# Fused LayerNorm, 16-head attention and top-2 gated expert FFN written as five hand-synchronised engine programs

A Trainium2 kernel in raw Bass, reviewed for correctness before it was run.

## The reference

~~~python
import numpy as np
import jax
import jax.numpy as jnp
def _softmax(x, axis=-1):
    return jax.nn.softmax(x, axis=axis)
def _gelu(x):
    return jax.nn.gelu(x, approximate=True)
def _silu(x):
    return jax.nn.silu(x)
def _sigmoid(x):
    return jax.nn.sigmoid(x)
def _layernorm(x, axis=-1, eps=1e-05):
    m = jnp.mean(x, axis=axis, keepdims=True)
    v = jnp.var(x, axis=axis, keepdims=True)
    return (x - m) / jnp.sqrt(v + eps)
def _scatter_add(tgt, idx, src, axis=0):
    return tgt.at[idx].add(src)
def _segment_sum(src, seg, n):
    return jax.ops.segment_sum(src, seg, n)
kernel_name = 'mk_prb_d1_jaxref_r8_9a3f7e'
def setup_inputs(seed: int=0):
    np.random.seed(seed)
    _w = jnp.asarray
    def _L0_attn_setup():
        import jax, jax.numpy as jnp
        import numpy as np
        B, S, E, H = (4, 256, 128, 16)
        D = E // H
        def _split_heads(x):
            b, s, _ = x.shape
            return x.reshape(b, s, H, D).transpose(0, 2, 1, 3)
        key = jax.random.key(seed)
        ks = jax.random.split(key, 6)
        scale = 1.0 / np.sqrt(E)
        return {'inputs': jax.random.normal(ks[0], (B, S, E), dtype=jnp.float32), 'Wq': jax.random.normal(ks[1], (E, E), dtype=jnp.float32) * scale, 'bq': jnp.zeros((E,), dtype=jnp.float32), 'Wk': jax.random.normal(ks[2], (E, E), dtype=jnp.float32) * scale, 'bk': jnp.zeros((E,), dtype=jnp.float32), 'Wv': jax.random.normal(ks[3], (E, E), dtype=jnp.float32) * scale, 'bv': jnp.zeros((E,), dtype=jnp.float32), 'Wo': jax.random.normal(ks[4], (E, E), dtype=jnp.float32) * scale, 'bo': jnp.zeros((E,), dtype=jnp.float32)}
    _L0_attn_in = _L0_attn_setup()
    def _L0_ffn_setup():
        import jax, jax.numpy as jnp
        import numpy as np
        TOP_K = 2
        key = jax.random.key(seed)
        k0, k1, k2, k3, k4 = jax.random.split(key, 5)
        B, S, D, H, E = (4, 256, 128, 256, 8)
        x = jax.random.normal(k0, (B, S, D), dtype=jnp.float32)
        router_w = jax.random.normal(k1, (E, D), dtype=jnp.float32) * D ** (-0.5)
        w_gate = jax.random.normal(k2, (E, D, H), dtype=jnp.float32) * D ** (-0.5)
        w_up = jax.random.normal(k3, (E, D, H), dtype=jnp.float32) * D ** (-0.5)
        w_down = jax.random.normal(k4, (E, H, D), dtype=jnp.float32) * H ** (-0.5)
        return {'x': x, 'router_w': router_w, 'w_gate': w_gate, 'w_up': w_up, 'w_down': w_down}
    _L0_ffn_in = _L0_ffn_setup()
    _d = {'L0_attn_inputs': _L0_attn_in['inputs'], 'L0_attn_Wq': _L0_attn_in['Wq'], 'L0_attn_bq': _L0_attn_in['bq'], 'L0_attn_Wk': _L0_attn_in['Wk'], 'L0_attn_bk': _L0_attn_in['bk'], 'L0_attn_Wv': _L0_attn_in['Wv'], 'L0_attn_bv': _L0_attn_in['bv'], 'L0_attn_Wo': _L0_attn_in['Wo'], 'L0_attn_bo': _L0_attn_in['bo'], 'L0_ffn_router_w': _L0_ffn_in['router_w'], 'L0_ffn_w_gate': _L0_ffn_in['w_gate'], 'L0_ffn_w_up': _L0_ffn_in['w_up'], 'L0_ffn_w_down': _L0_ffn_in['w_down']}
    _x0 = _d['L0_attn_inputs']
    _d['L0_attn_inputs'] = jax.random.normal(jax.random.fold_in(jax.random.key(seed), 1), (4, 1024, 128), dtype=_x0.dtype)
    del _x0
    return _d
def reference(L0_attn_inputs, L0_attn_Wq, L0_attn_bq, L0_attn_Wk, L0_attn_bk, L0_attn_Wv, L0_attn_bv, L0_attn_Wo, L0_attn_bo, L0_ffn_router_w, L0_ffn_w_gate, L0_ffn_w_up, L0_ffn_w_down):
    def _L0_attn_ref(inputs, Wq, bq, Wk, bk, Wv, bv, Wo, bo):
        import jax, jax.numpy as jnp
        import numpy as np
        B, S, E, H = (4, 256, 128, 16)
        D = E // H
        def _split_heads(x):
            b, s, _ = x.shape
            return x.reshape(b, s, H, D).transpose(0, 2, 1, 3)
        q = _split_heads(inputs @ Wq + bq)
        k = _split_heads(inputs @ Wk + bk)
        v = _split_heads(inputs @ Wv + bv)
        inv_sqrt_d = jnp.float32(1.0) / jnp.sqrt(jnp.float32(D))
        scores = jnp.einsum('bhqd,bhkd->bhqk', q, k) * inv_sqrt_d
        weights = jax.nn.softmax(scores, axis=-1)
        attn = jnp.einsum('bhqk,bhkd->bhqd', weights, v)
        attn = attn.transpose(0, 2, 1, 3).reshape(inputs.shape[0], -1, E)
        return attn @ Wo + bo
    def _L0_ffn_ref(x, router_w, w_gate, w_up, w_down):
        import jax, jax.numpy as jnp
        import numpy as np
        TOP_K = 2
        B, S, D = x.shape
        E = router_w.shape[0]
        xt = x.reshape(-1, D)
        logits = xt @ router_w.T
        topk_vals, topk_idx = jax.lax.top_k(logits, TOP_K)
        g = jax.nn.sigmoid(topk_vals)
        g = g / (g.sum(axis=-1, keepdims=True) + 1e-10)
        out = jnp.zeros_like(xt)
        for e in range(E):
            ge = jnp.sum(jnp.where(topk_idx == e, g, jnp.zeros_like(g)), axis=-1)
            h = jax.nn.silu(xt @ w_gate[e]) * (xt @ w_up[e])
            out = out + ge[:, None] * (h @ w_down[e])
        return out.reshape(B, S, D)
    x = L0_attn_inputs
    xn = _layernorm(x, axis=-1)
    x = x + _L0_attn_ref(xn, L0_attn_Wq, L0_attn_bq, L0_attn_Wk, L0_attn_bk, L0_attn_Wv, L0_attn_bv, L0_attn_Wo, L0_attn_bo) + _L0_ffn_ref(xn, L0_ffn_router_w, L0_ffn_w_gate, L0_ffn_w_up, L0_ffn_w_down)
    return x
_drawn_inputs = setup_inputs
def setup_inputs(seed=0):
    import zlib
    import numpy as np
    out = dict(_drawn_inputs(seed))
    spreads = {'L0_attn_bq': (0.0, 0.8),
     'L0_attn_bk': (0.0, 0.8),
     'L0_attn_bv': (0.0, 0.1),
     'L0_attn_bo': (0.0, 0.1)}
    factors = {}
    for name, (base, spread) in spreads.items():
        noise = np.random.default_rng([zlib.crc32(name.encode()), seed]).standard_normal(out[name].shape)
        drawn = base * np.exp(spread * noise) if base else spread * noise
        out[name] = jnp.asarray(drawn.astype(out[name].dtype))
    for name, factor in factors.items():
        out[name] = (out[name] * factor).astype(out[name].dtype)
    return out
~~~

## The kernel

A first version; none has passed the check yet.

The kernel computes `x + attention(LN(x)) + MoE(LN(x))` for 4×1024×128 in one launch, with a program and explicit semaphores per engine. It normalises and transposes the tokens, computes V and router logits, runs all eight experts with broadcast gates, and splits Q and K into three bf16 parts so that one 72-row contraction recovers fp32 scores. Attention is pipelined over 32 half-groups. Row maxima for item n+2, the shift rows for n+1, the scores and PV for n, and the output transpose and division for n-1 overlap inside one step. A last loop projects with `Wo`, adds the FFN result and the residual, and stores.

~~~python
from contextlib import ExitStack
import numpy as np
import concourse.bass as bass
from concourse import mybir
F32 = mybir.dt.float32
BF16 = mybir.dt.bfloat16
ALU = mybir.AluOpType
ACT = mybir.ActivationFunctionType
AX = mybir.AxisListType
P = 128
B, S, E = 4, 1024, 128
H = 16
D = E // H
NE = 8
F = 256
T = B * S
NT = T // P
CH = 512
NC = T // CH
TPC = CH // P
HG = 4
NG = B * H // HG
NH = 2 * NG
KT = S // P
PARTS = 3
ROWS = PARTS * PARTS * D
SHIFT = 96
KX = SHIFT
KS = SHIFT + PARTS
NBUF = 3
SCALE = float(np.float32(1.0) / np.sqrt(np.float32(D)))
EPS = 1e-5
BIG = 1.7e38
LOADS = 16 * (PARTS + PARTS * PARTS)
def build(nc, x, Wq, bq, Wk, bk, Wv, bv, Wo, bo, router_w, w_gate, w_up, w_down, out):
    ctx = ExitStack()
    with ctx:
        ctx.enter_context(nc.allow_non_contiguous_dma(reason="bias columns"))
        def sb(name, shape, dt=F32):
            return ctx.enter_context(nc.sbuf_tensor(name, shape, dt))
        def sem(name):
            return ctx.enter_context(nc.semaphore(name))
        def dram(name, shape, dt):
            return nc.dram_tensor(name, shape, dt).ap()
        parts_dram = [dram(f"{z}_parts", [B, HG, 2, PARTS, D * HG, CH], BF16) for z in "qk"]
        gates_dram = dram("gates", [NE, T], F32)
        shift_dram = dram("shift", [2, PARTS, HG * TPC, P], BF16)
        x_ffn = sb("x_ffn", [P, T])
        x_all = x_ffn[:, :].rearrange("p (n e) -> p n e", e=E)
        xnT_attn = sb("xnT_attn", [P, T])
        attn_all = xnT_attn[:, :].rearrange("p (n q c) -> p n q c", n=NH, q=TPC)
        v_all = sb("v_all", [P, B, HG, KT, HG * D])
        w_gu = sb("w_gu", [P, 2, NE, F])
        probs = w_gu[:, :, :, :].rearrange("p a b c -> p (a b c)").rearrange(
            "p (u a h q) -> p u a h q", u=2, a=2, h=2)
        w_dn = sb("w_dn", [P, NE, F // P, E])
        wq_in, wk_in, wv, wo = (sb(n, [P, E]) for n in ("wq_in", "wk_in", "wv", "wo"))
        wqk = sb("wqk", [P, 2, E])
        bqk = sb("bqk", [P, 2])
        bq_in = sb("bq_in", [P, 1])
        bo_col = sb("bo_col", [P, 1])
        bv_row = sb("bv_row", [P, E])
        rw_in = sb("rw_in", [NE, E])
        rwT = sb("rwT", [P, NE])
        ident = sb("ident", [P, P])
        rank = sb("rank", [P, NE])
        stats = sb("stats", [P, NT, 6])
        mom = sb("mom", [P, 5, NT])
        xn = sb("xn", [P, 2, TPC, E])
        xnT_st = sb("xnT_st", [P, 2, CH])
        lg = sb("lg", [P, NT, NE])
        gm = sb("gm", [P, 8, 2, NT])
        gate_en = sb("gate_en", [P, NE, NT])
        gate_T = sb("gate_T", [P, 2, P])
        gate_bc = sb("gate_bc", [P, 4, 2, CH])
        silu = sb("silu", [P, 2, CH])
        hu = sb("hu", [P, 2, CH])
        hid = sb("hid", [P, 4, CH])
        gt = hid[:, :, :].rearrange("p a t -> p (a t)")[:, 0:6 * NT * NE].rearrange("p (k n e) -> p k n e", k=6, e=NE)
        qk_f = sb("qk_f", [P, 2, CH])
        qk_r = sb("qk_r", [P, 2, CH])
        qk_p = sb("qk_p", [P, 2, 2, PARTS, CH], BF16)
        qk_buf = sb("qk_buf", [P, NBUF, 2, 2, HG, CH], BF16)
        q_sb = [qk_buf[:, s, 0] for s in range(NBUF)]
        k_sb = [qk_buf[:, s, 1] for s in range(NBUF)]
        vx = [sb(f"vx{s}", [P, KT, HG, 32]) for s in range(NBUF)]
        mx = sb("mx", [P, 2, HG * TPC, 2])
        mneg = sb("mneg", [P, 2, HG * TPC])
        m_parts = sb("m_parts", [HG * TPC, 2, PARTS, P], BF16)
        m_rest = sb("m_rest", [HG * TPC, 2, P])
        oT = xn[:, :, :, :].rearrange("p s j e -> p s (j e)")
        recip = sb("recip", [P, 2, HG * TPC])
        late = [qk_buf[:, s].rearrange("p z a h q -> p (z a h q)").bitcast(F32) for s in range(NBUF)]
        def late_tile(s, k):
            return late[s][:, k * CH:(k + 1) * CH]
        ps = ctx.enter_context(nc.psum_tensor("ps", [P, 8, CH], F32))
        x_t = x.rearrange("b (m p) e -> p (b m) e", p=P)
        out_c = out.rearrange("b (a q p) e -> (b a) p q e", a=2, q=TPC)
        x_c = x.rearrange("b (a q p) e -> (b a) p q e", a=2, q=TPC)
        def sems(name, n=2):
            return [sem(f"{name}{k}") for k in range(n)]
        x_in, proj_in, small_in, ffn_in = sems("x_in", 4), sem("proj_in"), sem("small_in"), sem("ffn_in")
        ident_step, const_step, stat_done, mom_step = (sem(n) for n in ("ident_step", "const_step", "stat_done", "mom_step"))
        var_ready, std_ready, rw_T, rw_ready = (sem(n) for n in ("var_ready", "std_ready", "rw_T", "rw_ready"))
        xn_ready, xn_T, xnT_st_ready, xnT_ready = (sems(n) for n in ("xn_ready", "xn_T", "xnT_st_ready", "xnT_ready"))
        v_ps, v_ready = sems("v_ps"), sems("v_ready")
        gexp_in, gexp_out, gate_ready, gate_Tps = (sem(n) for n in ("gexp_in", "gexp_out", "gate_ready", "gate_Tps"))
        gate_Tsb, gate_stored, gate_in = sem("gate_Tsb"), sem("gate_stored"), sems("gate_in", 4)
        gu_ready, silu_ready, hu_ready = (sems(n) for n in ("gu_ready", "silu_ready", "hu_ready"))
        hid_ready, down_done, ffn_ready = sems("hid_ready", 4), sems("down_done", 4), sems("ffn_ready")
        qk_ps, qk_f_ready, parts_ready, split_step = sems("qk_ps"), sems("qk_f_ready"), sems("parts_ready"), sem("split_step")
        parts_stored, qk_in = sems("parts_stored"), sems("qk_in", NBUF)
        rows_const, vx_const, vx_ready = sem("rows_const"), sem("vx_const"), sem("vx_ready")
        scores_ready, exp_done, pv_done = sem("scores_ready"), sem("exp_done"), sem("pv_done")
        x_ready, max_done, mneg_ready, m_T = (sem(n) for n in ("x_ready", "max_done", "mneg_ready", "m_T"))
        m_hi, m_read, m_mid, m_rest2, m_split = (sem(n) for n in ("m_hi", "m_read", "m_mid", "m_rest2", "m_split"))
        m_stored, m_in = sem("m_stored"), sem("m_in")
        o_out, o_T, recip_ready, attn_ready = (sem(n) for n in ("o_out", "o_T", "recip_ready", "attn_ready"))
        a_staged, a_T, a_sb, a_proj, y_T_in, y_T, y_ready = (sems(n) for n in (
            "a_staged", "a_T", "a_sb", "a_proj", "y_T_in", "y_T", "y_ready"))
        x2_in, y_out = sems("x2_in"), sems("y_out")
        def group(i, c):
            return 3 * i + c // 2
        def buf(c):
            return (c // 2) % NBUF
        def turn(i, c):
            return i + c // 2 // NBUF
        def over_halves(eng, step):
            for c in range(2):
                step(0, c, c)
            with eng.Fori(0, (NH - 8) // 6) as i:
                for c in range(2, 8):
                    step(i, c, None)
            for c in range(NH - 6, NH):
                step(0, c, c)
        block = ctx.enter_context(nc.Block())
        @block.sync
        def _(sp):
            for k in range(4):
                n = NT // 4
                sp.dma_start(x_all[:, k * n:(k + 1) * n, :], x_t[:, k * n:(k + 1) * n, :]).then_inc(x_in[k], 16)
            sp.dma_start(wv[:, :], Wv).then_inc(proj_in, 16)
            sp.dma_start(wq_in[:, :], Wq).then_inc(proj_in, 16)
            sp.dma_start(wk_in[:, :], Wk).then_inc(proj_in, 16)
            sp.dma_start(wo[:, :], Wo).then_inc(proj_in, 16)
            sp.dma_start(rw_in[:, :], router_w).then_inc(small_in, 16)
            sp.dma_start(bv_row[:, :], bv.rearrange("(a e) -> a e", a=1).broadcast_to([P, E])).then_inc(small_in, 16)
            sp.dma_start(bo_col[:, :], bo.rearrange("(e a) -> e a", a=1)).then_inc(small_in, 16)
            for g in range(HG):
                for col, b_dram in ((bq_in[:, 0:1], bq), (bqk[:, 1:2], bk)):
                    for d in range(D):
                        r = g * 32 + d * HG
                        src = b_dram.rearrange("(g h d a) -> g d h a", g=HG, h=HG, a=1)[g, d]
                        sp.dma_start(col[r:r + HG, :], src).then_inc(small_in, 16)
            sp.dma_start(w_gu[:, 0, :, :], w_gate.rearrange("e d f -> d e f")).then_inc(ffn_in, 16)
            sp.dma_start(w_gu[:, 1, :, :], w_up.rearrange("e d f -> d e f")).then_inc(ffn_in, 16)
            sp.dma_start(w_dn[:, :, :, :].rearrange("p e k d -> p (e k) d"),
                         w_down.rearrange("e (k p) d -> p (e k) d", p=P)).then_inc(ffn_in, 16)
            sp.wait_ge(gate_Tsb, 1)
            sp.dma_start(gates_dram.rearrange("(k e) (n t) -> (e n) k t", k=2, t=P), gate_T[:, :, :]).then_inc(gate_stored, 16)
            sp.wait_ge(gate_stored, 16)
            def load_gates(c, r):
                sp.dma_start(gate_bc[:, r, :, :],
                             gates_dram[2 * r:2 * r + 2, bass.ds(c * CH, CH)].rearrange("(a e) t -> a e t", a=1)
                             .broadcast_to([P, 2, CH])).then_inc(gate_in[r], 16)
            def serve_chunk(i, s, more):
                c = 2 * i + s
                if more:
                    for r in range(4):
                        sp.wait_ge(hid_ready[3], 4 * c + r + 1)
                        load_gates(c + 1, r)
                for z in range(2):
                    sp.wait_ge(parts_ready[z], c + 1)
                    for k in range(PARTS):
                        sp.dma_start(parts_dram[z][bass.ds(i, 1), :, s, k].rearrange("b g r t -> (b g) r t"),
                                     qk_p[:, s, z, k, :]).then_inc(parts_stored[s], 16)
            for r in range(4):
                load_gates(0, r)
            with sp.Fori(0, NC // 2 - 1) as i:
                for s in range(2):
                    serve_chunk(i, s, True)
            serve_chunk(NC // 2 - 1, 0, True)
            serve_chunk(NC // 2 - 1, 1, False)
            for s in range(2):
                sp.wait_ge(parts_stored[s], 16 * 2 * PARTS * (NC // 2))
            def load_group(g, s):
                k_src = parts_dram[1].rearrange("b g a k (d h) t -> (b g) (k d) a (h t)", h=HG)[bass.ds(g, 1)] \
                    .rearrange("g r a t -> (g r) a t")
                for copy in range(PARTS):
                    r = copy * PARTS * D
                    sp.dma_start(k_sb[s][r:r + PARTS * D].rearrange("r a h t -> r a (h t)"), k_src).then_inc(qk_in[s], 16)
                for part in range(PARTS):
                    q_src = parts_dram[0].rearrange("b g a k (d h) t -> (b g) k d a (h t)", h=HG)[bass.ds(g, 1), part] \
                        .rearrange("g r a t -> (g r) a t")
                    for copy in range(PARTS):
                        r = (part * PARTS + copy) * D
                        sp.dma_start(q_sb[s][r:r + D].rearrange("r a h t -> r a (h t)"), q_src).then_inc(qk_in[s], 16)
            sp.wait_ge(rows_const, 3)
            for g in range(NBUF):
                load_group(g, g)
            def step(i, c, n):
                if c % 2 == 0 and c >= 2 and (n is None or n + 4 < NH):
                    sp.wait_ge(scores_ready, 32 * group(i, c))
                    load_group(group(i, c + 4), buf(c + 4))
            over_halves(sp, step)
            sp.wait_ge(attn_ready, NH)
            for s in range(2):
                sp.dma_start(late_tile(s, 3).rearrange("p (q e) -> p q e", e=E), x_c[s]).then_inc(x2_in[s], 16)
            with sp.Fori(0, NC // 2 - 1) as i:
                for s in range(2):
                    sp.wait_ge(y_ready[s], i + 1)
                    sp.dma_start(out_c[bass.ds(2 * i + s, 1)].rearrange("c p q e -> (c p) q e"),
                                 late_tile(2, s).rearrange("p (q e) -> p q e", e=E)).then_inc(y_out[s], 16)
                    sp.dma_start(late_tile(s, 3).rearrange("p (q e) -> p q e", e=E),
                                 x_c[bass.ds(2 * i + s + 2, 1)].rearrange("c p q e -> (c p) q e")).then_inc(x2_in[s], 16)
            for s in range(2):
                sp.wait_ge(y_ready[s], NC // 2)
                sp.dma_start(out_c[NC - 2 + s], late_tile(2, s).rearrange("p (q e) -> p q e", e=E)).then_inc(y_out[s], 16)
            for s in range(2):
                sp.wait_ge(y_out[s], 16 * (NC // 2))
        @block.gpsimd
        def _(pool):
            pool.memset(ident[:, :], 0.0).then_inc(ident_step, 1)
            pool.wait_ge(ident_step, 1)
            pool.affine_select(out=ident[:, :], in_=ident[:, :], compare_op=ALU.not_equal, fill=1.0, base=0,
                               pattern=[[-1, P]], channel_multiplier=1).then_inc(ident_step, 1)
            for s in range(NBUF):
                pool.memset(qk_buf[64:96, s], 0.0)
                pool.memset(qk_buf[96:128, s, 0], 0.0)
                pool.memset(qk_buf[96:128, s, 1], 1.0).then_inc(rows_const, 1)
            for s in range(NBUF):
                pool.memset(vx[s][:, :, :, D + 1:32], 0.0)
                pool.memset(vx[s][:, :, :, D:D + 1], 1.0).then_inc(vx_const, 1)
            with pool.Fori(0, NC // 2) as i:
                for s in range(2):
                    pool.wait_ge(xnT_st_ready[s], i + 1)
                    pool.tensor_copy(xnT_attn[:, bass.ds((2 * i + s) * CH, CH)], xnT_st[:, s, :]).then_inc(xnT_ready[s], 1)
            def fill_v(g, s):
                pool.tensor_copy(vx[s][:, :, :, 0:D],
                                 v_all[:, :, :, :, :].rearrange("p b g k (h d) -> p (b g) k h d", d=D)[:, bass.ds(g, 1)]
                                 .rearrange("p a k h d -> p (a k) h d")).then_inc(vx_ready, 1)
            for s in range(2):
                pool.wait_ge(v_ready[s], NC // 2)
            pool.wait_ge(vx_const, NBUF)
            for g in range(NBUF):
                fill_v(g, g)
            with pool.Fori(0, NC // 2) as i:
                for s in range(2):
                    for z in range(2):
                        m = 4 * (4 * i + 2 * s + z)
                        part = qk_p[:, s, z]
                        pool.wait_ge(qk_f_ready[z], 2 * i + s + 1)
                        pool.wait_ge(parts_stored[s], 16 * 2 * PARTS * i)
                        pool.tensor_copy(part[:, 0], qk_f[:, z]).then_inc(split_step, 1)
                        pool.wait_ge(split_step, m + 1)
                        pool.tensor_tensor(qk_r[:, 0], qk_f[:, z], part[:, 0], ALU.subtract).then_inc(split_step, 1)
                        pool.wait_ge(split_step, m + 2)
                        pool.tensor_copy(part[:, 1], qk_r[:, 0]).then_inc(split_step, 1)
                        pool.wait_ge(split_step, m + 3)
                        pool.tensor_tensor(qk_r[:, 1], qk_r[:, 0], part[:, 1], ALU.subtract).then_inc(split_step, 1)
                        pool.wait_ge(split_step, m + 4)
                        pool.tensor_copy(part[:, 2], qk_r[:, 1]).then_inc(parts_ready[z], 1)
            def shift_rows(i, c):
                n = 6 * i + c
                pool.wait_ge(m_split, n + 1)
                if c >= 1:
                    pool.wait_ge(m_in, 16 * n)
                pool.dma_start(shift_dram[c % 2].rearrange("k a t -> a k t"), m_parts[:, c % 2]).then_inc(m_stored, 16)
                pool.wait_ge(m_stored, 16 * n + 16)
                pool.dma_start(q_sb[buf(c)][SHIFT:SHIFT + PARTS, c % 2].rearrange("r h q -> r (h q)"),
                               shift_dram[c % 2].rearrange("k a t -> k (a t)")).then_inc(m_in, 16)
            pool.wait_ge(qk_in[0], LOADS)
            shift_rows(0, 0)
            def step(i, c, n):
                if c % 2 == 0 and c >= 2 and (n is None or n + 4 < NH):
                    pool.wait_ge(pv_done, 16 * group(i, c))
                    fill_v(group(i, c + 4), buf(c + 4))
                if n is None or n + 1 < NH:
                    shift_rows(i, c + 1)
            over_halves(pool, step)
        @block.scalar
        def _(act):
            act.wait_ge(var_ready, 1)
            act.activation(mom[:, 4, :], mom[:, 3, :], ACT.Sqrt).then_inc(std_ready, 1)
            act.wait_ge(rw_T, 1)
            act.activation(rwT[:, :], ps[:, 6, 0:NE], ACT.Copy).then_inc(rw_ready, 1)
            with act.Fori(0, NC // 2) as i:
                for s in range(2):
                    act.wait_ge(xn_T[s], i + 1)
                    act.wait_ge(v_ps[s], i)
                    act.wait_ge(xnT_ready[s], i)
                    act.activation(xnT_st[:, s, :], ps[:, s, :], ACT.Copy).then_inc(xnT_st_ready[s], 1)
            act.wait_ge(gexp_in, 1)
            act.activation(gm[:, 2], gm[:, 1], ACT.Exp).then_inc(gexp_out, 1)
            act.wait_ge(gate_Tps, 1)
            act.activation(gate_T[:, :, :], ps[:, 6, 0:2 * P].rearrange("p (k t) -> p k t", k=2), ACT.Copy).then_inc(gate_Tsb, 1)
            with act.Fori(0, NC // 2) as i:
                for s in range(2):
                    c = 2 * i + s
                    for j in range(16):
                        k = j % 2
                        act.wait_ge(gu_ready[k], 8 * c + j // 2 + 1)
                        act.wait_ge(hu_ready[k], 8 * c + j // 2)
                        act.activation(silu[:, k, :], ps[:, k, :], ACT.Silu).then_inc(silu_ready[k], 1)
                    for z in range(2):
                        act.wait_ge(qk_ps[z], c + 1)
                        act.wait_ge(parts_ready[z], c)
                        act.activation(qk_f[:, z, :], ps[:, 6 + z, :], ACT.Identity, bias=bqk[:, z:z + 1],
                                       scale=SCALE if z == 0 else 1.0).then_inc(qk_f_ready[z], 1)
                    act.wait_ge(down_done[3], 4 * c + 4)
                    act.activation(x_ffn[:, bass.ds(c * CH, CH)], ps[:, 4 + s, :], ACT.Copy).then_inc(ffn_ready[s], 1)
            def step(i, c, n):
                for kt in range(KT):
                    u = 8 * (6 * i + c) + kt
                    for pair in range(2):
                        act.wait_ge(scores_ready, 2 * u + pair + 1)
                        if pair == 0 and (n is None or u >= 2):
                            act.wait_ge(pv_done, u - 1)
                        act.activation(probs[:, kt % 2, pair], ps[:, 2 * pair:2 * pair + 2, :], ACT.Exp).then_inc(exp_done, 1)
                    if kt == 0 and (n is None or n >= 1):
                        evacuate(i, c - 1, n is None or n >= 3)
            def evacuate(i, c, reused):
                n = 6 * i + c
                act.wait_ge(pv_done, 8 * n + 8)
                if reused:
                    act.wait_ge(o_T, n - 1)
                act.activation(oT[:, c % 2, :], ps[:, 6, :], ACT.Copy).then_inc(o_out, 1)
            over_halves(act, step)
            evacuate(0, NH - 1, True)
            with act.Fori(0, NC // 2) as i:
                for s in range(2):
                    act.wait_ge(a_T[s], i + 1)
                    act.wait_ge(a_proj[s], i)
                    act.activation(late_tile(s, 1), ps[:, s, :], ACT.Copy).then_inc(a_sb[s], 1)
        @block.vector
        def _(dve):
            step_no = [0]
            def then(ins):
                step_no[0] += 1
                ins.then_inc(mom_step, 1)
                dve.wait_ge(mom_step, step_no[0])
            dve.memset(rank[:, :], 0.0).then_inc(const_step, 1)
            dve.wait_ge(const_step, 1)
            for e in range(NE):
                dve.memset(rank[:, e:e + 1], float(NE - e)).then_inc(const_step, 1)
            for k in range(4):
                dve.wait_ge(x_in[k], 16)
                with dve.Fori(k * NT // 4, (k + 1) * NT // 4) as n:
                    dve.bn_stats(stats[:, bass.ds(n, 1), :].rearrange("p a s -> p (a s)"),
                                 x_all[:, bass.ds(n, 1), :].rearrange("p a e -> p (a e)")).then_inc(stat_done, 1)
            dve.wait_ge(stat_done, NT)
            mean_e, m2_e, mean_o, m2_o = (stats[:, :, k] for k in (1, 2, 4, 5))
            then(dve.tensor_tensor(mom[:, 0, :], mean_e, mean_o, ALU.add))
            then(dve.tensor_scalar(mom[:, 0, :], mom[:, 0, :], 0.5, None, ALU.mult))
            then(dve.tensor_tensor(mom[:, 1, :], mean_e, mean_o, ALU.subtract))
            then(dve.scalar_tensor_tensor(mom[:, 1, :], mom[:, 1, :], 0.25, mom[:, 1, :], ALU.mult, ALU.mult))
            then(dve.tensor_tensor(mom[:, 2, :], m2_e, m2_o, ALU.add))
            then(dve.scalar_tensor_tensor(mom[:, 2, :], mom[:, 2, :], 1.0 / E, mom[:, 1, :], ALU.mult, ALU.add))
            dve.tensor_scalar(mom[:, 3, :], mom[:, 2, :], EPS, None, ALU.add).then_inc(var_ready, 1)
            dve.wait_ge(std_ready, 1)
            then(dve.reciprocal(mom[:, 1, :], mom[:, 4, :]))
            dve.wait_ge(proj_in, 64)
            for z, w in enumerate((wq_in, wk_in)):
                dve.tensor_copy(wqk[:, z, :].rearrange("p (g d h) -> p g d h", g=HG, d=D),
                                w[:, :].rearrange("p (g h d) -> p g d h", g=HG, h=HG)).then_inc(const_step, 1)
            dve.wait_ge(small_in, 16 * (3 + 2 * HG * D))
            dve.tensor_scalar(bqk[:, 0:1], bq_in[:, :], SCALE, None, ALU.mult).then_inc(const_step, 1)
            with dve.Fori(0, NC // 2) as i:
                for s in range(2):
                    dve.wait_ge(xn_T[s], i)
                    for j in range(TPC):
                        n = (2 * i + s) * TPC + j
                        ins = dve.tensor_scalar(xn[:, s, j, :], x_all[:, bass.ds(n, 1), :].rearrange("p a e -> p (a e)"),
                                                mom[:, 0, bass.ds(n, 1)], mom[:, 1, bass.ds(n, 1)],
                                                ALU.subtract, ALU.mult)
                    ins.then_inc(xn_ready[s], 1)
                for s in range(2):
                    c = 2 * i + s
                    dve.wait_ge(v_ps[s], i + 1)
                    dve.tensor_copy(lg[:, bass.ds(c * TPC, TPC), :],
                                    ps[:, 4 + s, 0:TPC * NE].rearrange("p (j e) -> p j e", e=NE))
                    dve.tensor_tensor(v_all[:, bass.ds(i, 1), :, s * TPC:(s + 1) * TPC, :]
                                      .rearrange("p b g k c -> p (b k) g c"),
                                      ps[:, 2 + s, :].rearrange("p (k g c) -> p k g c", k=TPC, g=HG),
                                      bv_row[:, :].rearrange("p (a g c) -> p a g c", a=1, g=HG)
                                      .broadcast_to([P, TPC, HG, HG * D]), ALU.add).then_inc(v_ready[s], 1)
            for s in range(2):
                dve.wait_ge(v_ready[s], NC // 2)
            dve.wait_ge(const_step, NE + 1)
            rank_bc = rank[:, :].rearrange("p (a e) -> p a e", a=1).broadcast_to([P, NT, NE])
            def bc(v):
                return v.rearrange("p (n a) -> p n a", a=1).broadcast_to([P, NT, NE])
            def largest(logits, k):
                then(dve.tensor_reduce(gm[:, 0, k, :], logits, AX.X, ALU.max))
                then(dve.tensor_tensor(gt[:, 0], logits, bc(gm[:, 0, k, :]), ALU.is_equal))
                then(dve.tensor_tensor(gt[:, 0], gt[:, 0], rank_bc, ALU.mult))
                then(dve.tensor_reduce(gm[:, 7, k, :], gt[:, 0], AX.X, ALU.max))
                then(dve.tensor_tensor(gt[:, 1 + k], rank_bc, bc(gm[:, 7, k, :]), ALU.is_equal))
            largest(lg[:, :, :], 0)
            then(dve.tensor_scalar(gt[:, 3], gt[:, 1], -2.0 * BIG, BIG, ALU.mult, ALU.add))
            then(dve.tensor_tensor(gt[:, 3], gt[:, 3], lg[:, :, :], ALU.min))
            largest(gt[:, 3], 1)
            dve.tensor_scalar(gm[:, 1], gm[:, 0], -1.0, 80.0, ALU.mult, ALU.min).then_inc(gexp_in, 1)
            dve.wait_ge(gexp_out, 1)
            then(dve.tensor_scalar(gm[:, 3], gm[:, 2], 1.0, None, ALU.add))
            then(dve.reciprocal(gm[:, 4], gm[:, 3]))
            then(dve.tensor_tensor(gm[:, 5, 0, :], gm[:, 4, 0, :], gm[:, 4, 1, :], ALU.add))
            then(dve.tensor_scalar(gm[:, 5, 0, :], gm[:, 5, 0, :], 1e-10, None, ALU.add))
            then(dve.reciprocal(gm[:, 5, 1, :], gm[:, 5, 0, :]))
            for k in range(2):
                then(dve.tensor_tensor(gm[:, 6, k, :], gm[:, 4, k, :], gm[:, 5, 1, :], ALU.mult))
            for k in range(2):
                then(dve.tensor_tensor(gt[:, 4 + k], gt[:, 1 + k], bc(gm[:, 6, k, :]), ALU.mult))
            dve.tensor_tensor(gate_en[:, :, :].rearrange("p e n -> p n e"), gt[:, 4], gt[:, 5], ALU.add).then_inc(gate_ready, 1)
            with dve.Fori(0, NC // 2) as i:
                for s in range(2):
                    c = 2 * i + s
                    for j in range(16):
                        k, r, e = j % 2, j // 4, (j // 2) % 2
                        dve.wait_ge(silu_ready[k], 8 * c + j // 2 + 1)
                        dve.tensor_tensor(hu[:, k, :], silu[:, k, :], ps[:, 2 + k, :], ALU.mult).then_inc(hu_ready[k], 1)
                        if j % 4 == 0:
                            dve.wait_ge(gate_in[r], 16 * c + 16)
                        dve.wait_ge(hu_ready[k], 8 * c + j // 2 + 1)
                        dve.wait_ge(down_done[j % 4], 4 * c + j // 4)
                        dve.tensor_tensor(hid[:, j % 4, :], hu[:, k, :], gate_bc[:, r, e, :], ALU.mult).then_inc(hid_ready[j % 4], 1)
            def maxima(i, c, kt):
                n = 6 * i + c
                for j in range(4 * kt, 4 * kt + 4):
                    dve.wait_ge(x_ready, 32 * n + j + 1)
                    dve.tensor_reduce(mx[:, c % 2, j // 2, j % 2:j % 2 + 1], ps[:, 4 + j % 2, :], AX.X, ALU.max).then_inc(max_done, 1)
            def negate(i, c, reused):
                n = 6 * i + c
                dve.wait_ge(max_done, 32 * n + 32)
                if reused:
                    dve.wait_ge(m_T, n - 1)
                dve.tensor_reduce(mneg[:, c % 2, :], mx[:, c % 2, :, :], AX.X, ALU.max, negate=True).then_inc(mneg_ready, 1)
            def split_max(i, c, reused):
                n, k = 6 * i + c, c % 2
                src = ps[0:HG * TPC, 7, 0:P]
                dve.wait_ge(m_T, n + 1)
                if reused:
                    dve.wait_ge(m_stored, 16 * n - 16)
                dve.tensor_copy(m_parts[:, k, 0], src).then_inc(m_hi, 1)
                dve.wait_ge(m_hi, n + 1)
                dve.tensor_tensor(m_rest[:, 0], src, m_parts[:, k, 0], ALU.subtract).then_inc(m_read, 1)
                dve.wait_ge(m_read, n + 1)
                dve.tensor_copy(m_parts[:, k, 1], m_rest[:, 0]).then_inc(m_mid, 1)
                dve.wait_ge(m_mid, n + 1)
                dve.tensor_tensor(m_rest[:, 1], m_rest[:, 0], m_parts[:, k, 1], ALU.subtract).then_inc(m_rest2, 1)
                dve.wait_ge(m_rest2, n + 1)
                dve.tensor_copy(m_parts[:, k, 2], m_rest[:, 1]).then_inc(m_split, 1)
            def divide(i, c):
                n = 6 * i + c
                o = ps[:, 7, :].rearrange("p (a c) -> p a c", c=32)
                dve.wait_ge(o_T, n + 1)
                dve.reciprocal(recip[:, c % 2, :], o[:, :, D:D + 1].rearrange("p a c -> p (a c)")).then_inc(recip_ready, 1)
                dve.wait_ge(recip_ready, n + 1)
                dve.tensor_tensor(attn_all[:, bass.ds(n, 1), :, :].rearrange("p n q (h d) -> p (n q h) d", d=D),
                                  o[:, :, 0:D],
                                  recip[:, c % 2, :].rearrange("p (a c) -> p a c", c=1).broadcast_to([P, HG * TPC, D]),
                                  ALU.mult).then_inc(attn_ready, 1)
            for c in range(2):
                for kt in range(KT):
                    maxima(0, c, kt)
                negate(0, c, False)
            split_max(0, 0, False)
            def step(i, c, n):
                for kt in range(KT):
                    if n is None or n + 2 < NH:
                        maxima(i, c + 2, kt)
                    if kt == 3 and (n is None or n + 1 < NH):
                        split_max(i, c + 1, n is None or n >= 1)
                    if kt == 6 and (n is None or n >= 1):
                        divide(i, c - 1)
                if n is None or n + 2 < NH:
                    negate(i, c + 2, True)
            over_halves(dve, step)
            divide(0, NH - 1)
            dve.wait_ge(attn_ready, NH)
            with dve.Fori(0, NC // 2) as i:
                for s in range(2):
                    dve.wait_ge(a_T[s], i)
                    for q in range(TPC):
                        ins = dve.tensor_copy(late_tile(s, 0)[:, q * E:(q + 1) * E].rearrange("p (g c) -> p g c", g=HG),
                                              xnT_attn[:, :].rearrange("p (b g a q c) -> p b a q g c", b=B, g=HG, a=2, q=TPC)
                                              [:, bass.ds(i, 1), s, q].rearrange("p b g c -> p (b g) c"))
                    ins.then_inc(a_staged[s], 1)
                for s in range(2):
                    dve.wait_ge(a_proj[s], i + 1)
                    dve.wait_ge(y_T[s], i)
                    dve.scalar_tensor_tensor(late_tile(s, 2), ps[:, 2 + s, :], bo_col[:, 0:1],
                                             x_ffn[:, bass.ds((2 * i + s) * CH, CH)], ALU.add, ALU.add).then_inc(y_T_in[s], 1)
                for s in range(2):
                    dve.wait_ge(y_T[s], i + 1)
                    dve.wait_ge(x2_in[s], 16 * i + 16)
                    dve.wait_ge(y_out[s], 16 * i)
                    dve.tensor_tensor(late_tile(2, s), ps[:, 4 + s, :], late_tile(s, 3), ALU.add).then_inc(y_ready[s], 1)
        @block.tensor
        def _(pe):
            pe.wait_ge(ident_step, 2)
            pe.wait_ge(small_in, 16 * (3 + 2 * HG * D))
            pe.transpose(ps[:, 6, 0:NE], rw_in[:, :], ident[0:NE, 0:NE]).then_inc(rw_T, 1)
            pe.wait_ge(rw_ready, 1)
            pe.wait_ge(proj_in, 64)
            with pe.Fori(0, NC // 2) as i:
                for s in range(2):
                    pe.wait_ge(xn_ready[s], i + 1)
                    pe.wait_ge(xnT_st_ready[s], i)
                    for j in range(TPC):
                        mm = pe.transpose(ps[:, s, j * P:(j + 1) * P], xn[:, s, j, :], ident[:, :])
                    mm.then_inc(xn_T[s], 1)
                for s in range(2):
                    pe.wait_ge(xnT_st_ready[s], i + 1)
                    pe.wait_ge(v_ready[s], i)
                    for j in range(TPC):
                        tok = xnT_st[:, s, j * P:(j + 1) * P]
                        pe.matmul(ps[:, 4 + s, j * NE:(j + 1) * NE], tok, rwT[:, :], start=True, stop=True)
                        mm = pe.matmul(ps[:, 2 + s, j * E:(j + 1) * E], tok, wv[:, :], start=True, stop=True)
                    mm.then_inc(v_ps[s], 1)
            pe.wait_ge(gate_ready, 1)
            for k in range(2):
                mm = pe.transpose(ps[:, 6, k * P:(k + 1) * P],
                                  gate_en[:, 4 * k:4 * k + 4, :].rearrange("p e n -> p (e n)"), ident[:, :])
            mm.then_inc(gate_Tps, 1)
            pe.wait_ge(gate_Tsb, 1)
            pe.wait_ge(ffn_in, 48)
            pe.wait_ge(const_step, NE + 4)
            for s in range(2):
                pe.wait_ge(xnT_ready[s], NC // 2)
            with pe.Fori(0, NC // 2) as i:
                for s in range(2):
                    c = 2 * i + s
                    tokens = xnT_attn[:, bass.ds(c * CH, CH)]
                    def down(j):
                        pe.wait_ge(hid_ready[j % 4], 4 * c + j // 4 + 1)
                        if j == 0:
                            pe.wait_ge(ffn_ready[s], i)
                        pe.matmul(ps[:, 4 + s, :], w_dn[:, j // 2, j % 2, :], hid[:, j % 4, :],
                                  start=(j == 0), stop=(j == 15)).then_inc(down_done[j % 4], 1)
                    def project(z):
                        pe.wait_ge(qk_f_ready[z], c)
                        pe.matmul(ps[:, 6 + z, :], wqk[:, z, :], tokens, start=True, stop=True).then_inc(qk_ps[z], 1)
                    for j in range(16):
                        k, e, f = j % 2, j // 2, (j % 2) * P
                        pe.wait_ge(hu_ready[k], 8 * c + j // 2)
                        pe.matmul(ps[:, k, :], w_gu[:, 0, e, f:f + P], tokens, start=True, stop=True)
                        pe.matmul(ps[:, 2 + k, :], w_gu[:, 1, e, f:f + P], tokens, start=True, stop=True).then_inc(gu_ready[k], 1)
                        if j >= 2:
                            down(j - 2)
                    project(0)
                    down(14)
                    project(1)
                    down(15)
            for s in range(2):
                pe.wait_ge(ffn_ready[s], NC // 2)
                pe.wait_ge(qk_f_ready[s], NC)
            pe.wait_ge(rows_const, NBUF)
            def maxima(i, c, kt):
                n, s = 6 * i + c, buf(c)
                if kt == 0 and c % 2 == 0:
                    pe.wait_ge(qk_in[s], LOADS * (turn(i, c) + 1))
                for j in range(4 * kt, 4 * kt + 4):
                    h, q, half = j // 8, j // 2 % TPC, j % 2
                    if c >= 1 or j >= 2:
                        pe.wait_ge(max_done, 32 * n + j - 1)
                    pe.matmul(ps[:, 4 + half, :], q_sb[s][0:KX, c % 2, h, q * P:(q + 1) * P], k_sb[s][0:KX, half, h, :],
                              start=True, stop=True).then_inc(x_ready, 1)
            def turn_max(i, c, first):
                n = 6 * i + c
                pe.wait_ge(mneg_ready, n + 1)
                if not first:
                    pe.wait_ge(attn_ready, n - 2)
                pe.transpose(ps[0:HG * TPC, 7, 0:P], mneg[:, c % 2, :], ident[:, :]).then_inc(m_T, 1)
            def turn_output(i, c):
                n = 6 * i + c
                pe.wait_ge(o_out, n + 1)
                pe.wait_ge(m_read, min(n + 3, NH) if type(n) is int else n + 3)
                for q in range(TPC):
                    mm = pe.transpose(ps[:, 7, q * P:(q + 1) * P], oT[:, c % 2, q * P:(q + 1) * P], ident[:, :])
                mm.then_inc(o_T, 1)
            def scores(i, c, kt, first):
                n, s = 6 * i + c, buf(c)
                u = 8 * n + kt
                if kt == 0:
                    pe.wait_ge(m_in, 16 * n + 16)
                for pair in range(2):
                    if not first:
                        pe.wait_ge(exp_done, 2 * u + pair - 1)
                    for h in (2 * pair, 2 * pair + 1):
                        mm = pe.matmul(ps[:, h, :], k_sb[s][0:KS, kt // 4, h, kt % 4 * P:(kt % 4 + 1) * P],
                                       q_sb[s][0:KS, c % 2, h, :], start=True, stop=True)
                    mm.then_inc(scores_ready, 1)
            def weigh(i, c, kt):
                n, s = 6 * i + c, buf(c)
                pe.wait_ge(exp_done, 2 * (8 * n + kt) + 2)
                if kt == 0:
                    if c >= 1:
                        pe.wait_ge(o_out, n)
                    if c % 2 == 0:
                        pe.wait_ge(vx_ready, group(i, c) + 1)
                for h in range(HG):
                    mm = pe.matmul(ps[32 * h:32 * h + 32, 6, :], vx[s][:, kt, h, :], probs[:, kt % 2, h // 2, h % 2, :],
                                   start=(kt == 0), stop=(kt == KT - 1))
                mm.then_inc(pv_done, 1)
            for c in range(2):
                for kt in range(KT):
                    maxima(0, c, kt)
            turn_max(0, 0, True)
            def step(i, c, n):
                for kt in range(KT):
                    scores(i, c, kt, n == 0 and kt == 0)
                    if kt >= 1:
                        weigh(i, c, kt - 1)
                    elif n is None or n >= 1:
                        weigh(i, c - 1, KT - 1)
                    if n is None or n + 2 < NH:
                        maxima(i, c + 2, kt)
                    if kt == 2 and (n is None or n + 1 < NH):
                        turn_max(i, c + 1, n is not None and n < 2)
                    if kt == 5 and (n is None or n >= 1):
                        turn_output(i, c - 1)
            over_halves(pe, step)
            weigh(0, NH - 1, KT - 1)
            turn_output(0, NH - 1)
            with pe.Fori(0, NC // 2) as i:
                for s in range(2):
                    pe.wait_ge(a_staged[s], i + 1)
                    pe.wait_ge(a_sb[s], i)
                    for q in range(TPC):
                        mm = pe.transpose(ps[:, s, q * P:(q + 1) * P], late_tile(s, 0)[:, q * P:(q + 1) * P], ident[:, :])
                    mm.then_inc(a_T[s], 1)
                for s in range(2):
                    pe.wait_ge(a_sb[s], i + 1)
                    pe.wait_ge(y_T_in[s], i)
                    pe.matmul(ps[:, 2 + s, :], wo[:, :], late_tile(s, 1), start=True, stop=True).then_inc(a_proj[s], 1)
                for s in range(2):
                    pe.wait_ge(y_T_in[s], i + 1)
                    pe.wait_ge(y_ready[s], i)
                    for q in range(TPC):
                        mm = pe.transpose(ps[:, 4 + s, q * P:(q + 1) * P], late_tile(s, 2)[:, q * P:(q + 1) * P], ident[:, :])
                    mm.then_inc(y_T[s], 1)
_INS = ["L0_attn_inputs", "L0_attn_Wq", "L0_attn_bq", "L0_attn_Wk", "L0_attn_bk", "L0_attn_Wv", "L0_attn_bv",
        "L0_attn_Wo", "L0_attn_bo", "L0_ffn_router_w", "L0_ffn_w_gate", "L0_ffn_w_up", "L0_ffn_w_down"]
def kernel(**inputs):
    import concourse.bacc as bacc
    from concourse.bass_utils import run_bass_kernel_spmd
    nc = bacc.Bacc("TRN2", target_bir_lowering=False, num_devices=1)
    arrays, args = {}, []
    for name in _INS:
        a = np.ascontiguousarray(inputs[name])
        arrays[name] = a
        args.append(nc.dram_tensor(name, a.shape, mybir.dt.from_np(a.dtype), kind="ExternalInput").ap())
    y = nc.dram_tensor("y", (B, S, E), F32, kind="ExternalOutput").ap()
    build(nc, *args, y)
    return run_bass_kernel_spmd(nc, [arrays], core_ids=[0]).results[0]["y"]
~~~

## The check

The check is the build for the chip, then a run in the instruction-level simulator with its race detector on. The run must end, and the outputs must be finite and agree with the reference within bounds. The ways it can end:

A. it passes
B. a data race: two accesses to the same memory (SBUF, PSUM or DRAM) that nothing orders, a PSUM bank conflict among them
C. a semaphore race: a wait that different increments can meet, or an increment or clear that is not ordered with a wait and can change what the wait sees
D. deadlock or hang: instructions wait on each other for ever, whether the build finds the cycle, the simulator stops, or the run times out
E. NaN or inf turns up in an output or on the way
F. wrong values: finite, but they differ from the reference by more than the check allows
G. a read of memory that was never written or still holds another tile's data, or an access out of bounds
H. the build refuses the kernel: no space, an operand or instruction that the hardware rules do not allow, or a check of the builder such as low-precision accumulation
I. the chip stops the program with an error

## The review, before the run

**Capacity.** The SBUF tensors sum to about 210,900 bytes per partition against roughly 212,990 usable, so they fit narrowly. About 104 semaphores are declared.

**LayerNorm, V, router.** `xn` waits `xn_T[s] >= i`. `xnT_st` waits both `v_ps` and `xnT_ready`. Banks 2–5 wait `v_ready`. The statistics and top-2 chains wait after each step through `then`. `rank` breaks ties toward the lowest index, and `-2.0 * BIG` stays finite. Safe.

**FFN.** `hu_ready[k]` rises 8 per chunk and `hid_ready`/`down_done` 4 per chunk, which matches the waits. `load_gates(c + 1, r)` follows the last reader of that slot. `parts_stored[s]` gains 96 per turn, as waited. Safe.

**Q/K layout.** Row `(part*3+copy)*8+d` meets K part `copy`, so all nine products occur. Rows 72–95 are zeroed. Rows 96–98 hold the shift in Q and ones in K. `LOADS` = 192 matches 12 transfers. Reloading waits `scores_ready >= 32*G`, which frees group G-1. Safe.

**Builder doubt.** The parts store pairs a DRAM view `[4,32,512]` with an SBUF view `[128,512]`. The element counts agree but the shapes do not. Every other transfer matches shapes.

**Attention, banks 0–6.** Scores wait `exp_done >= 2u+pair-1`. `probs` waits `pv_done >= u-1`. Maxima wait `max_done >= 32n+j-1`. Bank 6 waits `o_out >= n`. `oT`, `mneg` and `m_parts` each wait on the use two items earlier. The loop and tail indices cover n = 0…31 once. No wait cycle was found.

**Bank 7.** It carries two things: the transposed maxima (`turn_max`, read by `split_max`) and the transposed output (`turn_output`, read by `divide`). The PE order in step n is `turn_max(n+1)` at kt 2, then `turn_output(n-1)` at kt 5.

- `turn_max(n+1)` against `split_max(n)`: the `m_in` wait in `scores` covers it.
- `turn_max(n+1)` against `divide(n-2)`: `pe.wait_ge(attn_ready, n - 2)`, evaluated for n+1, requires n-1 divisions. Covered.
- `turn_output(n-1)` against `split_max(n+1)`: the `m_read` wait covers it.
- `turn_output(n-1)` against `divide(n-2)`: `turn_output` has no `attn_ready` wait of its own. The one made by `turn_max` earlier in the same step covers it.

That cover ends with the tail. In step 31 the guard `n + 1 < NH` is 32 < 32, so `turn_max` is skipped. `turn_output(30)` then waits only `o_out >= 31` and `m_read >= min(33, 32) = 32`.

- The `m_read` increment comes from `split_max(31)`, at kt 3 of DVE's step 30. `divide(29)` follows it at kt 6.
- `o_out` comes from ACT, whose `evacuate(30)` waits only `pv_done` and `o_T >= 29`.
- The last `attn_ready` wait on PE was `turn_max(31)`, for 29, which covers divisions 0–28.
- After `divide(29)`, DVE signals only `recip_ready` and `attn_ready` until the final loop, and PE waits on neither again.

The bank 7 reads of `divide(29)` are therefore unordered with the transposes of `turn_output(30)`. The same holds for `divide(30)` against the final `turn_output(0, NH - 1)`. That call waits `o_out >= 32` and `m_read >= 32`, and its `evacuate` waits `o_T >= 30`.

In time the reads probably finish much earlier, since several score and PV tiles lie between, so the values would likely be right. A detector that follows ordering still has a DVE read and a PE write on the same bank and partitions with no path. The Trainium skill's PSUM page asks for semaphore guards by bank and quadrant, and here there is none.

**Final loop.** The aliased `late` tiles start after `attn_ready >= NH`. Each buffer waits for its last reader, and `x2_in` and `y_out` counts match. Safe.

Least trusted: the guards of `turn_output` in the last two items.

A 0.12, B 0.64, C 0.03, D 0.03, E 0.01, F 0.04, G 0.02, H 0.10, I 0.01

Forecast: B.

## The result

The version failed with a data race.

~~~text
RaceCondition: Serialization hazard (Pool instruction with Q7 core 4 writing SBUF partitions 64-79 then Pool instruction with Q7 core 0 writing SBUF partitions 64-79): the earlier instruction is Pool instruction #7 and engine Pool is only synchronized with Pool instructions through #5 when the current instruction issues; two Q7 cores both reading, or both writing, the same 16 SBUF partitions at the same time can corrupt data and hang the Pool engine (seen on trn2 hardware). Make the Pool engine wait for the earlier instruction's completion before it issues the current one.
Earlier instruction:
I-486 :  PL TensorScalarAffineSelect out=[dt.float32@ident_set:[[128, 128], [1, 128]]] in=[R[Pool_val_1065353216_487], dt.float32@ident_set:[[128, 128], [1, 128]]] base=0 pattern=[[-1, 128]] channel_multiplier=1 compare_op=AluOpType.not_equal fill_value=nan  update:S[ident_step]++1
Current instruction:
I-489 :  PL Memset out=[dt.bfloat16@qk_buf_set+1572864:[[24576, 32], [1, 8192]]] mode=Const constant=0 
~~~

## The repair

A later version passed the same check. Against the failing version:

~~~diff
--- before.py
+++ after.py
@@ -64,6 +64,7 @@
         rwT = sb("rwT", [P, NE])
         ident = sb("ident", [P, P])
         rank = sb("rank", [P, NE])
+        zero = sb("zero", [P, 1])
         stats = sb("stats", [P, NT, 6])
         mom = sb("mom", [P, 5, NT])
         xn = sb("xn", [P, 2, TPC, E])
@@ -195,13 +196,24 @@
                     for copy in range(PARTS):
                         r = (part * PARTS + copy) * D
                         sp.dma_start(q_sb[s][r:r + D].rearrange("r a h t -> r a (h t)"), q_src).then_inc(qk_in[s], 16)
-            sp.wait_ge(rows_const, 3)
+            sp.wait_ge(rows_const, 4 * NBUF)
             for g in range(NBUF):
                 load_group(g, g)
+            def shift_rows(i, c):
+                n = 6 * i + c
+                sp.wait_ge(m_split, n + 1)
+                sp.dma_start(shift_dram[c % 2].rearrange("k a t -> a k t"), m_parts[:, c % 2]).then_inc(m_stored, 16)
+                sp.wait_ge(m_stored, 16 * n + 16)
+                sp.dma_start(q_sb[buf(c)][SHIFT:SHIFT + PARTS, c % 2].rearrange("r h q -> r (h q)"),
+                               shift_dram[c % 2].rearrange("k a t -> k (a t)")).then_inc(m_in, 16)
+            sp.wait_ge(qk_in[0], LOADS)
+            shift_rows(0, 0)
             def step(i, c, n):
                 if c % 2 == 0 and c >= 2 and (n is None or n + 4 < NH):
                     sp.wait_ge(scores_ready, 32 * group(i, c))
                     load_group(group(i, c + 4), buf(c + 4))
+                if n is None or n + 1 < NH:
+                    shift_rows(i, c + 1)
             over_halves(sp, step)
             sp.wait_ge(attn_ready, NH)
             for s in range(2):
@@ -221,24 +233,37 @@
         @block.gpsimd
         def _(pool):
             pool.memset(ident[:, :], 0.0).then_inc(ident_step, 1)
-            pool.wait_ge(ident_step, 1)
+            pool.memset(zero[:, :], 0.0).then_inc(ident_step, 1)
+            pool.wait_ge(ident_step, 2)
             pool.affine_select(out=ident[:, :], in_=ident[:, :], compare_op=ALU.not_equal, fill=1.0, base=0,
                                pattern=[[-1, P]], channel_multiplier=1).then_inc(ident_step, 1)
+            pool.wait_ge(ident_step, 3)
+            def copy(to, of, shape):
+                zero_bc = zero[:, :] if len(shape) == 1 else zero[:, :].rearrange("p (a b) -> p a b", a=1) \
+                    if len(shape) == 2 else zero[:, :].rearrange("p (a b c) -> p a b c", a=1, b=1)
+                return pool.tensor_tensor(to, of, zero_bc.broadcast_to([P, *shape]), ALU.add)
+            with pool.Fori(0, NC // 2) as i:
+                for s in range(2):
+                    pool.wait_ge(xnT_st_ready[s], i + 1)
+                    copy(xnT_attn[:, bass.ds((2 * i + s) * CH, CH)], xnT_st[:, s, :], [CH]).then_inc(xnT_ready[s], 1)
+            def fill_v(g, s):
+                copy(vx[s][:, :, :, 0:D],
+                                 v_all[:, :, :, :, :].rearrange("p b g k (h d) -> p (b g) k h d", d=D)[:, bass.ds(g, 1)]
+                     .rearrange("p a k h d -> p (a k) h d"), [KT, HG, D]).then_inc(vx_ready, 1)
+            for s in range(2):
+                pool.wait_ge(xnT_ready[s], NC // 2)
+            steps = 0
             for s in range(NBUF):
-                pool.memset(qk_buf[64:96, s], 0.0)
-                pool.memset(qk_buf[96:128, s, 0], 0.0)
-                pool.memset(qk_buf[96:128, s, 1], 1.0).then_inc(rows_const, 1)
+                for rows, z, value in ((slice(64, 96), 0, 0.0), (slice(64, 96), 1, 0.0),
+                                       (slice(96, 128), 0, 0.0), (slice(96, 128), 1, 1.0)):
+                    if steps:
+                        pool.wait_ge(rows_const, steps)
+                    pool.memset(qk_buf[rows, s, z], value).then_inc(rows_const, 1)
+                    steps += 1
+            pool.wait_ge(rows_const, steps)
             for s in range(NBUF):
                 pool.memset(vx[s][:, :, :, D + 1:32], 0.0)
                 pool.memset(vx[s][:, :, :, D:D + 1], 1.0).then_inc(vx_const, 1)
-            with pool.Fori(0, NC // 2) as i:
-                for s in range(2):
-                    pool.wait_ge(xnT_st_ready[s], i + 1)
-                    pool.tensor_copy(xnT_attn[:, bass.ds((2 * i + s) * CH, CH)], xnT_st[:, s, :]).then_inc(xnT_ready[s], 1)
-            def fill_v(g, s):
-                pool.tensor_copy(vx[s][:, :, :, 0:D],
-                                 v_all[:, :, :, :, :].rearrange("p b g k (h d) -> p (b g) k h d", d=D)[:, bass.ds(g, 1)]
-                                 .rearrange("p a k h d -> p (a k) h d")).then_inc(vx_ready, 1)
             for s in range(2):
                 pool.wait_ge(v_ready[s], NC // 2)
             pool.wait_ge(vx_const, NBUF)
@@ -251,32 +276,19 @@
                         part = qk_p[:, s, z]
                         pool.wait_ge(qk_f_ready[z], 2 * i + s + 1)
                         pool.wait_ge(parts_stored[s], 16 * 2 * PARTS * i)
-                        pool.tensor_copy(part[:, 0], qk_f[:, z]).then_inc(split_step, 1)
+                        copy(part[:, 0], qk_f[:, z], [CH]).then_inc(split_step, 1)
                         pool.wait_ge(split_step, m + 1)
                         pool.tensor_tensor(qk_r[:, 0], qk_f[:, z], part[:, 0], ALU.subtract).then_inc(split_step, 1)
                         pool.wait_ge(split_step, m + 2)
-                        pool.tensor_copy(part[:, 1], qk_r[:, 0]).then_inc(split_step, 1)
+                        copy(part[:, 1], qk_r[:, 0], [CH]).then_inc(split_step, 1)
                         pool.wait_ge(split_step, m + 3)
                         pool.tensor_tensor(qk_r[:, 1], qk_r[:, 0], part[:, 1], ALU.subtract).then_inc(split_step, 1)
                         pool.wait_ge(split_step, m + 4)
-                        pool.tensor_copy(part[:, 2], qk_r[:, 1]).then_inc(parts_ready[z], 1)
-            def shift_rows(i, c):
-                n = 6 * i + c
-                pool.wait_ge(m_split, n + 1)
-                if c >= 1:
-                    pool.wait_ge(m_in, 16 * n)
-                pool.dma_start(shift_dram[c % 2].rearrange("k a t -> a k t"), m_parts[:, c % 2]).then_inc(m_stored, 16)
-                pool.wait_ge(m_stored, 16 * n + 16)
-                pool.dma_start(q_sb[buf(c)][SHIFT:SHIFT + PARTS, c % 2].rearrange("r h q -> r (h q)"),
-                               shift_dram[c % 2].rearrange("k a t -> k (a t)")).then_inc(m_in, 16)
-            pool.wait_ge(qk_in[0], LOADS)
-            shift_rows(0, 0)
+                        copy(part[:, 2], qk_r[:, 1], [CH]).then_inc(parts_ready[z], 1)
             def step(i, c, n):
                 if c % 2 == 0 and c >= 2 and (n is None or n + 4 < NH):
                     pool.wait_ge(pv_done, 16 * group(i, c))
                     fill_v(group(i, c + 4), buf(c + 4))
-                if n is None or n + 1 < NH:
-                    shift_rows(i, c + 1)
             over_halves(pool, step)
         @block.scalar
         def _(act):
@@ -498,7 +510,7 @@
                     dve.tensor_tensor(late_tile(2, s), ps[:, 4 + s, :], late_tile(s, 3), ALU.add).then_inc(y_ready[s], 1)
         @block.tensor
         def _(pe):
-            pe.wait_ge(ident_step, 2)
+            pe.wait_ge(ident_step, 3)
             pe.wait_ge(small_in, 16 * (3 + 2 * HG * D))
             pe.transpose(ps[:, 6, 0:NE], rw_in[:, :], ident[0:NE, 0:NE]).then_inc(rw_T, 1)
             pe.wait_ge(rw_ready, 1)
@@ -555,7 +567,7 @@
             for s in range(2):
                 pe.wait_ge(ffn_ready[s], NC // 2)
                 pe.wait_ge(qk_f_ready[s], NC)
-            pe.wait_ge(rows_const, NBUF)
+            pe.wait_ge(rows_const, 4 * NBUF)
             def maxima(i, c, kt):
                 n, s = 6 * i + c, buf(c)
                 if kt == 0 and c % 2 == 0:
@@ -575,7 +587,10 @@
             def turn_output(i, c):
                 n = 6 * i + c
                 pe.wait_ge(o_out, n + 1)
-                pe.wait_ge(m_read, min(n + 3, NH) if type(n) is int else n + 3)
+                if type(n) is int and n >= NH - 2:
+                    pe.wait_ge(attn_ready, n)
+                else:
+                    pe.wait_ge(m_read, n + 3)
                 for q in range(TPC):
                     mm = pe.transpose(ps[:, 7, q * P:(q + 1) * P], oT[:, c % 2, q * P:(q + 1) * P], ident[:, :])
                 mm.then_inc(o_T, 1)
~~~

## Which parts matter

Each of these was run through the same check:

- only the part of the repair at lines 67 to 201 (from `stats = sb("stats", [P, NT, 6])`) of the failing version: failed with a data race, as before
- only the part of the repair at lines 278 to 501 (from `if n is None or n + 1 < NH:`) of the failing version: failed with a data race, as before
- only the part of the repair at lines 558 to 578 (from `pe.wait_ge(rows_const, NBUF)`) of the failing version: failed with a data race, as before
- the repair without its part at lines 234 to 254 (from `with pool.Fori(0, NC // 2) as i:`) of the failing version: failed with a data race ("RaceCondition: Single-core race (core 0) / WRITE(xnT_attn) without proper synchronization with prior op READ(xnT_attn) which is PE instruction #129, but this WRITE is only synchronized with PE instructions through #81. / Prior Instruction I-4564 :  PE Matmult out=[dt.float32@ps_set+1024:[[4096, 128], [1, 512]]] in=[dt.float32@xnT_attn_set:R[PE_tmp_4498][[4096, 128], [1, 512]], dt.float32@w_gu_set+3328:[[4096, 128], [1, 128]]] start_tensor_calc=True stop_tensor_calc=True tile_size=(128, 128) tile_position=(0, 0)  update:S[gu_ready0]++1")
- the repair without its part at lines 258 to 273 (from `pool.tensor_copy(part[:, 1], qk_r[:, 0]).then_inc(split_step, 1)`) of the failing version: failed with a data race ("RaceCondition: Single-core race (core 0) / WRITE(shift) without proper synchronization with prior op WRITE(shift) that updates m_stored to 16, but this WRITE only waited on m_stored >= 0. Both are SDMA packets (numbered per (queue, engine) ring, over the whole run, in the order their producers registered them): prior is packets on HWDGE queue of SP (qSPDynamicHW) engines 0,1,2,3,4,5,6,7,8,9,10,11,12,13,14,15 (#195 on engine 0); current is packets on SWDGE queue 0 (qPoolDynamic) engines 0,1,2,3,4,5,6,7,8,9,10,11,12,13,14,15 (#0 on engine 0): different DMA")
- the repair without its part at lines 558 to 578 (from `pe.wait_ge(rows_const, NBUF)`) of the failing version: failed with a data race ("PsumBankConflict: PSUM bank conflict (core 0): PE WRITE(ps) and the earlier DVE READ(ps) both use PSUM bank 7, partitions 0-31, and nothing orders them: the earlier instruction is DVE instruction #1655 and engine PE is only synchronized with DVE instructions through #1653. Two engines may not access one 2048-byte PSUM bank within the same 32-partition quadrant at the same time, reads included and whether or not their bytes overlap (here partitions 0-127 on DVE and 0-127 on PE): the bank is one single-ported RAM per partition and the hardware does not arb")

## Why

**The fault.** The Pool program issues its first partial-partition memset while a full-width instruction may still be running.

- The earlier instruction is the `affine_select` on `ident`, over 128 partitions. It raises `ident_step`, and nothing in the Pool program waits for that second increment.
- The current one writes at `+1572864` with row step 24576. 1572864 / 24576 = 64, and 8192 elements is one `s` slice. It is therefore `pool.memset(qk_buf[64:96, s], 0.0)` for `s` = 0.

Pool's only wait so far is `pool.wait_ge(ident_step, 1)`, which covers the `ident` memset. Hence "only synchronized with Pool instructions through #5" while the earlier instruction is #7.

`ident` and `qk_buf` are different memory. The objection is that two Q7 cores serve the same 16 partitions: core 4 writes 64-79 for the 128-partition instruction, and core 0 writes 64-79 for the memset that starts at partition 64. The message thus shows cores counted from the instruction's start partition.

By the same reasoning the `qk_buf` memsets and the following 128-partition `vx` memsets were also unordered. The failing run stopped before reaching that place.

**What cures it.** The lines are in the Pool prologue:

- `pool.wait_ge(ident_step, 3)` after `affine_select`.
- The `xnT_ready` waits between the moved `xnT_attn` copies and the `qk_buf` memsets.
- `pool.wait_ge(rows_const, steps)` after those memsets, before `vx`.

These are real completion waits, so they order the cores and do not merely silence the check. No run isolates them. Three other parts, each applied alone, failed "as before", and every run that left out another part got past this message.

The waits between consecutive `qk_buf` memsets look stricter than the message requires, since by start-relative counting 64:96 and 96:128 share no partitions. By the same reasoning, a smaller repair of this hazard would be a Pool wait on `ident_step` 2 before the memsets and one on `rows_const` 3 before `vx` (not run).

**A second, later race.** The repair without lines 558 to 578 failed on PSUM bank 7. Counting DVE instructions from one:

- 379 precede attention.
- The attention prologue adds 66 + 5, giving 450.
- Item 0 adds 38 and items 1 to 29 add 40 each, giving 1648.
- In item 30, `split_max(31)` ends at #1653, and `divide(29)` is #1654 and #1655.

PE is synchronised through #1653 because `scores` for item 31 waits `m_in`, which follows `m_split`. `turn_output(30)` then overwrites bank 7 with nothing ordering it after `divide(29)`. The line `pe.wait_ge(attn_ready, n)` for the last two items cures this: 30 divisions before item 30's transposes, 31 before item 31's.

**Coupled or unrelated lines.** Leaving out 234 to 254 keeps both the old and the new `xnT_attn` copy loops, so the tensor is written again with nothing ordering that write after PE's reads. Leaving out 258 to 273 keeps `shift_rows(0, 0)` on Pool as well as on SP. Both failures come from half an edit.

The changed counts (`ident_step` 3, `rows_const` 4 * NBUF) follow the added increments.

The evidence does not settle whether moving the shift DMAs to SP, or replacing `tensor_copy` by an add of `zero`, was needed. Neither answers a message printed above.

## On a chip

Yes, by the tool message itself, which says such an overlap "can corrupt data and hang the Pool engine (seen on trn2 hardware)"; the Trainium skill's GPSIMD Engine Reference agrees that consecutive Pool instructions are no barrier between Q7 cores. The later bank 7 conflict would also matter if the accesses overlapped in time: the skill's PSUM page says a collision is a hardware error that can return wrong data. No run above was on a chip.

## The review in hindsight

The letter is right, but the first failure is a different race from the one named. The review examined bank 7 closely and never walked the Pool program instruction by instruction. "Rows 72–95 are zeroed" checked what the memsets write, not what runs on Pool just before them; the order between those Pool instructions was not examined.

The code shows that no Pool wait stands between the `affine_select` and `pool.memset(qk_buf[64:96, s], 0.0)`, and that the second starts at partition 64 while the first spans 128. That a memset starting at 64 is served from core 0 becomes plain only in the message.

The bank 7 finding was real: the run without lines 558 to 578 reports it, and the DVE count lands on `divide(29)`, the very read the review named. The step that decided it was checking the guard `n + 1 < NH` in the tail.

The builder doubt about the parts store was unfounded. That line is unchanged in the version that passed.

## What to carry to other kernels

On GpSimd, an instruction can start before the one ahead of it has completed. In a software pipeline, recheck each borrowed wait in the tail: when a guard drops the instruction that carried it, check whether the remaining users of that PSUM bank need a wait of their own. A first race can hide a second, so keep tracing after finding one.
